# A change to a kernel

A Trainium2 kernel in raw Bass. Each change is traced through the code before it is run; then its result is given, and at the end why.

## The inputs

The reference program's inputs, by name, type and shape:

~~~text
x: float32 [4, 128, 512]
ctx_512: float32 [4, 2048, 256]
L0_xattn_Wq: float32 [512, 512]
L0_xattn_bq: float32 [512]
L0_xattn_Wk: float32 [256, 512]
L0_xattn_bk: float32 [512]
L0_xattn_Wv: float32 [256, 512]
L0_xattn_bv: float32 [512]
L0_attn_D: float32 [512]
L0_attn_Lambda_re: float32 [64]
L0_attn_Lambda_im: float32 [64]
L0_attn_log_dt: float32 [512]
L0_attn_W_re: float32 [512, 64]
L0_attn_W_im: float32 [512, 64]
L0_ffn_w_gate: float32 [512, 8]
L0_ffn_b_gate: float32 [8]
L0_ffn_W1: float32 [8, 512, 2048]
L0_ffn_b1: float32 [8, 2048]
L0_ffn_W2: float32 [8, 2048, 512]
L0_ffn_b2: float32 [8, 512]
~~~

## The kernel

This version passes the check below. Parts that the changes do not touch are left out, as marked.

~~~python
from contextlib import ExitStack
import concourse.bass as bass
from concourse import mybir
F32 = mybir.dt.float32
F32R = mybir.dt.float32r
I32 = mybir.dt.int32
U32 = mybir.dt.uint32
ALU = mybir.AluOpType
ACT = mybir.ActivationFunctionType
AX = mybir.AxisListType.X
P = 128
NB, LQ, D = 4, 128, 512
LK, DC = 2048, 256
NS = 64
NE, DM = 8, 2048
DCH, CCH, MCH = D // P, DC // P, DM // P
KCH = LK // P
NQ = 4
# ... lines 19 to 34 stand in the diff
TABLES = {}
_at = 0
for _name, _n in (("ident", P), ("ones", P), ("cos_f", P), ("sin_f", P), ("cos_t", P), ("sin_t", P),
                  ("pick", P + BL - 1), ("own", HG), ("token", NB), ("earlier", P), ("iota", P), ("blocks", NB), ("rank_e", NE),
                  ("before_e", (NE + 1) * NE)):
# ... lines 40 to 46 stand in the diff
T0, T1, T2, O_BANK = 4, 5, 6, 7
H_BANK, T_BANK, Y_BANK = (4, 5), (6, 7), 0
FILLS = [(S_BANK[d], ("wqk", d)) for d in range(DCH)]
FILLS += [((T0, T1, T2, O_BANK)[b], ("xnT", b)) for b in range(NB)] + [(S_BANK[3], ("bias",))]
# ... lines 51 to 72 left out
def perceiver_layer(nc, x, ctx, ctx_turned, wq_t, wkb_t, bkq, wv, bv, log_dt, w_ri, lam, d_skip,
                    w_gate, b_gate, w1, b1, w2, b2, times, tables, out):
    sorted_rows = nc.dram_tensor("sorted_rows", ((NB + 1) * P, D + 2), F32, kind="Internal").ap()
    with ExitStack() as stack:
        def sb(name, shape, dt=F32):
            return stack.enter_context(nc.sbuf_tensor(name, shape, dt))
        def sem(name):
            return stack.enter_context(nc.semaphore(name))
        bank = stack.enter_context(nc.psum_tensor("bank", [P, 8, 512], F32))
# ... lines 82 to 91 stand in the diff
        hbuf = sb("hbuf", [P, 1024])
        late = sb("late", [P, 5 * D])
        kfreq = late[:, 0:2 * D].rearrange("p (k h) -> p k h", k=2)
        wri = late[:, 2 * D:4 * D].rearrange("p (k h) -> p k h", k=2)
        dt_sb = late[:, 4 * D:5 * D]
        xs_t = late[:].rearrange("p (c n) -> p c n", c=DCH)
        small_at = next_at()
        small = sb("small", [P, 1024])
        tab = sb("tab", [P, TABLE_COLS])
# ... lines 101 to 105 left out
        ident, ones = table("ident"), table("ones")
# ... lines 107 to 131 left out
        def steps_of(first, last):
            return slice(HG * first, HG * last)
        wk_at = 4 * D - DCH * WK
        wk_sb = late[:, wk_at:4 * D].rearrange("p (e c) -> p e c", e=DCH)
        spectra = [[half[:, i * D:(i + 1) * D] for i in range(4)] for half in (work[:, 2048:4096], probs)]
        xn2_t = wri[:, 1, :].rearrange("p (c n) -> p c n", c=DCH)
        wv_sb = hbuf[:].rearrange("p (c n) -> p c n", c=CCH)
        round_v = small[:].rearrange("p (a h) -> p a h", h=D)
        by_group = small[:].rearrange("p (g n) -> p g n", n=2 * HG)
# ... lines 141 to 158 stand in the diff
        _next = [0]
        def col(n):
            _next[0] += n
            assert _next[0] <= COLS
            return cols[:, _next[0] - n:_next[0]]
        lam_c, decay, times_c = col(2), col(1), col(AH + BL + 3)
        step_l, phase_c = times_c[:, 0:AH + BL], times_c[:, AH + BL:]
        step_mag, step_ph = col(AH + BL), step_l
        bn6, mv = col(6), col(2 * NB)
        rstd, var_eps, m_half = col(NB), col(NB), col(NB)
        bkq_sb = col(2 * DCH).rearrange("p (e k) -> p e k", k=2)
        bkq_prod, bkq_sum = col(DCH), col(1)
        qbias, wqb, q_bk = col(3), col(DCH), col(NB)
        row_stats, nbias = col(2 * NB * NQ), col(NB)
        qmax, rsum = row_stats[:, 0:NB * NQ], row_stats[:, NB * NQ:]
# ... lines 174 to 179 stand in the diff
            return tab[:, rt0 + i:rt0 + i + n]
        lmax = route(0, 4)
        lsub = route(4, 32).rearrange("p (b e) -> p b e", e=NE)
# ... lines 183 to 187 left out
        prob = x_ext[:, :, D:D + 1].rearrange("p b o -> p (b o)")
# ... lines 189 to 191 left out
        nwin = tab[:, rt1 + 32:rt1 + 40]
# ... lines 193 to 201 left out
        win_i = icols[:, 0:NE + 1]
        off_i = icols[:, 9:17]
# ... lines 204 to 207 left out
        filled = [sem(f"bank{k}_filled") for k in range(8)]
        drained = [sem(f"bank{k}_drained") for k in range(8)]
        place_loaded = [sem(f"place{k}_loaded") for k in range(NSLOT)]
# ... lines 211 to 218 left out
        b2_loaded = [sem(f"b2_{i}_loaded") for i in range(NB2)]
# ... lines 220 to 232 left out
        xn1_ready, bkq_ready, rmax_ready = sem("xn1_ready"), sem("bkq_ready"), sem("rmax_ready")
        u_ready, xn2_ready = sem("u_ready"), sem("xn2_ready")
        xn2_hi_ready, xn2_lo_ready = sem("xn2_hi_ready"), sem("xn2_lo_ready")
# ... lines 236 to 254 stand in the diff
            b, n = FILL_NO[what]
            eng.wait_ge(filled[b], n)
        def after_read(eng, what):
            b, n = FILL_NO[what]
            eng.wait_ge(drained[b], n)
        def may_fill(eng, what):
            b, n = FILL_NO[what]
            if n > 1:
                eng.wait_ge(drained[b], n - 1)
            return bank[:, b, :]
        def did_fill(ins, what):
            ins.then_inc(filled[FILL_NO[what][0]], 1)
        def may_read(eng, what):
            after_fill(eng, what)
            return bank[:, FILL_NO[what][0], :]
        def did_read(ins, what):
            ins.then_inc(drained[FILL_NO[what][0]], 1)
        def sorted_tokens(eng, c, copy):
# ... lines 273 to 307 stand in the diff
            sp.dma_start(dt_sb, log_dt.partition_broadcast(P)).then_inc(params_loaded, 16)
            sp.dma_start(wk_sb, wkb_t.rearrange("(e p) c -> p e c", p=P)).then_inc(qk_loaded, 16)
            def load_wq(d):
                sp.dma_start(wq_sb[:, :, d * P:(d + 1) * P],
                             wq_t[:, d * P:(d + 1) * P].rearrange("(e p) c -> p e c", p=P)).then_inc(wq_loaded[d], 16)
            def load_x(b):
                sp.dma_start(x_sb[:, b, :], x[b * P:(b + 1) * P, :]).then_inc(x_loaded[b], 16)
# ... lines 315 to 322 left out
            sp.dma_start(tab[:], tables).then_inc(tab_loaded, 16)
            def load_turned(b):
                sp.dma_start(ctx_t[b], ctx_turned[b].rearrange("(c p) n -> p c n", p=P)) \
                    .then_inc(place_loaded[2 * (b % 2)], 16)
            def load_context(b):
                sp.dma_start(ring[:, 2 * (b % 2) + 1, :], ctx[b].rearrange("(p k) c -> p (k c)", p=P)) \
                    .then_inc(place_loaded[2 * (b % 2) + 1], 16)
            load_turned(0)
            load_context(0)
            sp.dma_start(wv_sb, wv.rearrange("(c p) n -> p c n", p=P)).then_inc(wv_loaded, 16)
# ... lines 333 to 335 left out
            sp.dma_start(wri, w_ri.rearrange("k n h -> n k h")).then_inc(wri_loaded, 16)
            sp.dma_start(d_sb, d_skip).then_inc(d_loaded, 16)
            after_fill(sp, ("s", 0, NQ - 1))
            load_turned(2)
            after_fill(sp, ("s", 1, NQ - 1))
            load_turned(3)
            after_fill(sp, ("pv", 0))
            load_context(2)
            after_fill(sp, ("pv", 1))
# ... lines 345 to 351 stand in the diff
                else:
                    src = w2[e].rearrange("(m p) n -> p m n", p=P)[:, (u - 2) * 8:(u - 1) * 8, :]
                    dst = place.rearrange("p (m n) -> p m n", m=8)
# ... lines 355 to 382 stand in the diff
            act.dma_start(lam_c, lam).then_inc(params_loaded, 16)
            act.dma_start(times_c, times).then_inc(params_loaded, 16)
            act.dma_start(bkq_sb, bkq.rearrange("(e p) k -> p e k", p=P)).then_inc(bkq_loaded, 16)
            act.dma_start(wg_sb[:], w_gate.rearrange("(c p) e -> p c e", p=P)).then_inc(gate_loaded, 16)
            act.dma_start(bg_sb[:], b_gate.partition_broadcast(P)).then_inc(gate_loaded, 16)
# ... lines 388 to 401 left out
            def a_sines(i):
                act.wait_ge(a_phase_ready, 2 * i + 2)
                sines = a_tab[:, :, steps_of(max(4 * i, 1), 4 * i + 4)]
                act.activation(sines, sines, ACT.Sin, scale=-TWO_PI).then_inc(a_sin_ready, 1)
            def b_sines(i):
                act.wait_ge(b_turned_ready, 2 * i + 2)
                sines = b_sin1[:, max(4 * i, 1):4 * i + 4, :]
                act.activation(sines, sines, ACT.Sin, scale=-TWO_PI).then_inc(b_sin_ready, 1)
                act.wait_ge(half_ready, 2)
                sines = b_sin2[:, max(4 * i, 1):4 * i + 4, :]
                act.activation(sines, sines, ACT.Sin, scale=-TWO_PI, bias=quarter).then_inc(b_sin_ready, 1)
# ... lines 413 to 436 left out
            def softmax_exp(b, j):
# ... lines 438 to 442 left out
                did_read(act.activation(probs[:, j * 512:(j + 1) * 512], src, ACT.Exp,
                                        bias=nbias[:, b:b + 1], accum_out=rsum[:, NQ * b + j:NQ * b + j + 1]),
# ... lines 445 to 450 left out
            def a_magnitudes(first, last):
                act.wait_ge(step_mag_ready, 1)
                for step in range(first, last):
# ... lines 454 to 457 left out
                    ins = act.activation(a_mags[i][:, :, steps_of(k, k + 1)], heads(dt_sb), ACT.Exp,
                                         scale=step_mag[:, step:step + 1])
# ... lines 460 to 524 left out
            act.activation(pick_r[:], table("pick"), ACT.Identity).then_inc(pick_ready, 1)
# ... lines 526 to 534 left out
            def rows_high(b):
                act.wait_ge(xn2_ready, b + 1)
                act.activation(xn2_hi[b], xn2[:, b, :], ACT.Identity).then_inc(xn2_hi_ready, 1)
# ... lines 538 to 540 left out
            after_fill(act, ("k3", 1))
            act.dma_start(b1_sb, b1).then_inc(bias_loaded, 16)
            act.wait_ge(lsub_ready, 1)
            act.activation(lexp, lsub, ACT.Exp).then_inc(lexp_ready, 1)
            act.wait_ge(windows_ready, 2)
            bounds = [act.value_load(win_i[0:1, e:e + 1], min_val=0, max_val=MAXW) for e in range(2)]
# ... lines 547 to 616 stand in the diff
            def link(ins):
                steps[0] += 1
                ins.then_inc(dve_step, 1)
                dve.wait_ge(dve_step, steps[0])
            dve.memset(m_half, -0.5).then_inc(half_ready, 1)
            dve.memset(quarter, TWO_PI / 4).then_inc(half_ready, 1)
            dve.wait_ge(dt_ready, 2)
            dve.tensor_scalar(step_mag, step_l, decay, -1.0, ALU.mult, ALU.mult).then_inc(step_mag_ready, 1)
            dve.tensor_scalar(step_ph, step_l, lam_c[:, 1:2], 1.0 / TWO_PI, ALU.mult, ALU.mult) \
                .then_inc(step_ph_ready, 1)
            def phases(turns, whole, n, ready):
# ... lines 628 to 631 left out
                dve.tensor_tensor(turns, whole, turns, ALU.subtract).then_inc(ready, 1)
            def a_phases(i):
                first, last = max(2 * i, 1), 2 * i + 2
                phases(a_tab[:, :, steps_of(first, last)], by_group[:, :, steps_of(0, last - first)], i + 1, a_phase_ready)
            def b_phases(i):
                first, last = max(2 * i, 1), 2 * i + 2
                phases(b_sin1[:, first:last, :], round_v[:, 0:last - first, :], AH // 2 + i + 1, b_phase_ready)
            def b_turned(i):
                dve.wait_ge(b_phase_ready, i + 1)
                dve.wait_ge(rows_sent, 32)
                here = b_sin1[:, max(2 * i, 1):2 * i + 2, :]
                dve.scalar_tensor_tensor(out=b_sin2[:, max(2 * i, 1):2 * i + 2, :], in0=here, scalar=-0.25, in1=here,
                                         op0=ALU.is_lt, op1=ALU.add).then_inc(b_turned_ready, 1)
# ... lines 645 to 669 left out
            dve.tensor_reduce(bkq_sum, bkq_prod, AX, ALU.add).then_inc(bkq_ready, 1)
# ... lines 671 to 691 left out
            def row_bias(b):
                link(dve.tensor_reduce(rmax, qmax[:, NQ * b:NQ * b + NQ], AX, ALU.max))
                link(dve.tensor_tensor(rmax_q, rmax, q_bk[:, b:b + 1], ALU.add))
                dve.tensor_tensor(nbias[:, b:b + 1], q_bk[:, b:b + 1], rmax_q, ALU.subtract).then_inc(rmax_ready, 1)
            def a_table(i):
# ... lines 697 to 699 left out
                rows = a_tab[:, :, steps_of(4 * i + first, 4 * i + 4)]
                dve.tensor_tensor(rows, rows, a_mags[i][:, :, steps_of(first, 4)], ALU.mult).then_inc(a_mags_used, 1)
# ... lines 702 to 709 left out
            def b_sum(i):
                rows = fine(i)
                return dve.tensor_tensor(b_sin1[:, rows, :], b_sin1[:, rows, :], b_sin2[:, rows, :], ALU.add)
            def b_table(i):
                rows = fine(i)
# ... lines 715 to 724 left out
                did_read(dve.tensor_tensor(dst, src[:, :, :, two, :], own, ALU.mult), ("k1", f))
# ... lines 726 to 735 left out
                did_read(dve.tensor_copy(k_time, src), ("k2",))
# ... lines 737 to 871 left out
            def rows_low(b):
                dve.wait_ge(xn2_hi_ready, b + 1)
                dve.wait_ge(xn2_ready, b + 1)
                dve.tensor_tensor(xn2_lo[b], xn2[:, b, :], xn2_hi[b], ALU.subtract).then_inc(xn2_lo_ready, 1)
# ... lines 876 to 893 left out
            dve.tensor_tensor(lsub, logits, per_e(lmax), ALU.subtract).then_inc(lsub_ready, 1)
# ... lines 895 to 898 left out
            for b in range(NB):
                link(dve.tensor_tensor(seq_before[:, b + 1, :], seq_before[:, b, :], seq_counts[:, b, :], ALU.add))
            counts = seq_before[:, NB, :]
            did_read(dve.tensor_tensor(slot_e, seq_before[:, 0:NB, :], ranks, ALU.add), ("route",))
# ... lines 903 to 909 stand in the diff
            link(dve.tensor_reduce(slot, slot_e, AX, ALU.add))
            link(dve.tensor_tensor(slot_k, slot.unsqueeze(2).to_broadcast([P, NB, NB]),
                                   table("blocks").unsqueeze(1).to_broadcast([P, NB, NB]), ALU.subtract))
            for b in range(NB):
                dve.tensor_tensor(onehot[:, b, :].rearrange("p (k s) -> p k s", k=NB),
                                  table("iota").unsqueeze(1).to_broadcast([P, NB, P]),
                                  slot_k[:, b, :].unsqueeze(2).to_broadcast([P, NB, P]), ALU.is_equal) \
                    .then_inc(onehot_ready, 1)
            link(dve.tensor_scalar(nwin, nwin, ROUND, None, ALU.add))
            link(dve.tensor_scalar(nwin, nwin, ROUND, None, ALU.subtract))
            link(dve.tensor_tensor(cum_prod, before, nwin.unsqueeze(1).to_broadcast([P, NE + 1, NE]), ALU.mult))
            link(dve.tensor_reduce(cum9, cum_prod, AX, ALU.add))
            dve.tensor_copy(win_i, cum9).then_inc(windows_ready, 1)
# ... lines 923 to 992 stand in the diff
                tiles = slice(0, NB) if k == 1 else slice((k - 2) % NB, (k - 2) % NB + 1)
                pool.wait_ge(var_ready, k)
                pool.tensor_tensor(rstd[:, tiles], var_eps[:, tiles], m_half[:, tiles], ALU.pow) \
# ... lines 996 to 999 left out
            for i in range(2):
                rows = slice(i * P // 2, (i + 1) * P // 2)
                pool.dma_start(sorted_rows[NB * P:, :][rows], pad_rows[rows]).then_inc(rows_sent, 16)
# ... lines 1003 to 1007 left out
            for b in range(NB):
                pool.wait_ge(xn1_ready, b + 1)
                pool.dma_start(x_sb[:, b, :], bv.partition_broadcast(P), accum_op=ALU.add).then_inc(bias_added_to[b], 16)
            for k in range(1, 2 * NB + 1):
                inverse_root(k + 1)
            pool.wait_ge(rows_ready, 2)
            pool.wait_ge(prob_ready, 1)
            for b in range(NB):
                pool.indirect_dma_start(sorted_rows, bass.IndirectOffsetOnAxis(ap=row_i[:, b:b + 1], axis=0),
# ... lines 1017 to 1041 stand in the diff
                return slice(c * P, (c + 1) * P)
            def keep_warm(n, row):
                for _ in range(n):
                    pe.matmul(bank[:, O_BANK, 0:row.shape[1]], row[:, 0:P], row, start=True, stop=True)
# ... lines 1046 to 1085 left out
            def scores(b, j):
                dst = may_fill(pe, ("s", b, j))
                if j == 0:
                    pe.wait_ge(place_loaded[2 * (b % 2)], 16 * (b // 2 + 1))
# ... lines 1090 to 1101 left out
            def probs_context(b, quarters=range(NQ)):
                for j in quarters:
                    if j == 0:
                        may_fill(pe, ("pv", b))
                        pe.wait_ge(place_loaded[2 * (b % 2) + 1], 16 * (b // 2 + 1))
# ... lines 1107 to 1119 left out
            def kernel_in_time():
# ... lines 1121 to 1124 left out
                pe.wait_ge(k_hi_ready, K1 // 2)
                for half in (k_hi, k_lo):
                    if half is k_lo:
                        pe.wait_ge(k_lo_ready, K1 // 2)
# ... lines 1129 to 1234 left out
            def sorting(c, batches):
                for b in batches:
                    dst = may_fill(pe, ("xs", c)) if b == 0 else bank[:, S_BANK[c], :]
                    pe.wait_ge(onehot_ready, b + 1)
                    pe.wait_ge(xn2_lo_ready, b + 1)
                    pe.matmul(dst, xn2_hi[b][:, col_slice(c)], onehot[:, b, :], start=b == 0, stop=False)
                    ins = pe.matmul(dst, xn2_lo[b][:, col_slice(c)], onehot[:, b, :], start=False, stop=b == NB - 1)
                if b == NB - 1:
                    did_fill(ins, ("xs", c))
# ... lines 1244 to 1287 stand in the diff
                pe.wait_ge(drained[b], FILL_COUNT[b])
# ... lines 1289 to 1307 stand in the diff
    def put(name, value):
        lo, hi = TABLES[name]
# ... lines 1310 to 1312 left out
    put("ident", np.eye(P))
# ... lines 1314 to 1370 left out
~~~

## The check

Each version is built for the chip and then run in the instruction-level simulator with its race detector on. The run must end, and the outputs must be finite and agree with the reference within bounds. A version can fail by a data race, a semaphore race, a deadlock, NaN or inf, wrong values, a read of memory that it has not written, or a refusal by the build. The simulator fills memory that was never written with NaN and refuses most reads of bytes that still belong to an earlier tile.

## Change 1, to the kernel above

~~~diff
--- before.py
+++ after.py
@@ -19,16 +19,15 @@
 KPQ = KCH // NQ
 AH, BL = 16, 8
 HG = P // AH
-MAXW = NE + (NB * LQ - NE) // P
-HB_CH = 4
+CT = 4
+TW = P // CT
+MAXW = NE + (NB * LQ - NE) // TW
 NB2 = 2
-NSLOT = 8
-NSPLIT = 4
-BLOCKS = (("h", 0), ("h", 1), ("h", 2), ("o", 0), ("h", 3), ("o", 1), ("o", 2), ("o", 3))
-PARTS = 2 * len(BLOCKS)
-WHOLE = (6, 14, 15)
-HALVED = PARTS - len(WHOLE)
+RING = 10
+NSLOT = RING + 1
 UNITS = 4
+HN = 1024 // CT
+HC = HN // P
 EPS = 1e-5
 ROUND = 1.5 * 2.0 ** 23
 TWO_PI = 6.283185307179586
@@ -40,7 +39,7 @@
     TABLES[_name] = (_at, _at + _n)
     _at += _n
 TABLE_COLS = _at
-COLS = 148
+COLS = 152
 K1 = 16
 WK = DC + 4
 S_BANK = [0, 1, 2, 3]
@@ -82,10 +81,12 @@
         def next_at():
             return -(-nc.sbuf_base // 32) * 32
         ring_at = next_at()
-        ring = sb("ring", [P, NSLOT + 2, 4096])
+        ring = sb("ring", [P, RING, 4096])
         x_ext = sb("x_ext", [P, NB, D + 2])
         x_sb = x_ext[:, :, 0:D]
-        x_rows_w = x_ext[:, 0, :]
+        x_rows_w = x_ext[0:TW, 0, :]
+        y_part = [x_ext[0:TW, k, 0:D] for k in (1, 2)]
+        y_sum = x_ext[0:TW, 3, 0:D]
         work_at = next_at()
         work = sb("work", [P, 4096])
         hbuf_at = next_at()
@@ -141,18 +142,16 @@
         pad_rows = work[:, 0:D + 2]
         k_time = small[:, 0:D]
         b1_sb = small[:, 0:NE * MCH].rearrange("p (e c) -> p e c", e=NE)
-        y_out = small[:, 512:1024]
-        b2_sb = [work[:, i * D:(i + 1) * D] for i in range(NB2)]
-        hid = [work[:, 2048 + i * D:2560 + i * D] for i in range(2)]
-        w_hi = nc.alloc_sbuf_tensor_at("w_hi", [P, NSPLIT, 2, 512], F32R, offset=ring_at + NSLOT * 16384)
-        w_lo = nc.alloc_sbuf_tensor_at("w_lo", [P, NSPLIT, 2, 512], F32R, offset=ring_at + (NSLOT + 1) * 16384)
-        x_hi = nc.alloc_sbuf_tensor_at("x_hi", [P, DCH, P], F32R, offset=work_at + 3072 * 4)
-        x_lo = nc.alloc_sbuf_tensor_at("x_lo", [P, DCH, P], F32R, offset=work_at + 3584 * 4)
+        xw = small[:, NE * MCH:NE * MCH + DCH * TW].rearrange("p (c n) -> p c n", c=DCH)
+        y_out = small[0:TW, 512:1024]
+        b2_sb = [tab[0:TW, P + i * D:P + (i + 1) * D] for i in range(NB2)]
+        hid = [hbuf[:, i * HN:(i + 1) * HN] for i in range(2)]
+        h_t = [hbuf[:, (2 + i) * HN:(3 + i) * HN].rearrange("p (c j n) -> p c j n", c=HC, j=CT) for i in range(2)]
+        w_hi = nc.alloc_sbuf_tensor_at("w_hi", [P, 4, 2, 512], F32R, offset=ring_at + 8 * 16384)
+        w_lo = nc.alloc_sbuf_tensor_at("w_lo", [P, 4, 2, 512], F32R, offset=ring_at + 9 * 16384)
         k_hi = w_hi[:].rearrange("p a b n -> p (a b) n")
         k_lo = nc.alloc_sbuf_tensor_at("k_lo", [P, BL, D], F32R, offset=ring_at + 6 * 16384)
         pick_r = nc.alloc_sbuf_tensor_at("pick_r", [P, P + BL - 1], F32R, offset=small_at + 512 * 4)
-        h_hi = nc.alloc_sbuf_tensor_at("h_hi", [P, 2, HB_CH, P], F32R, offset=hbuf_at)
-        h_lo = nc.alloc_sbuf_tensor_at("h_lo", [P, 2, HB_CH, P], F32R, offset=work_at + 1024 * 4)
         xn2_hi = [w_hi[:, 2 + b // 2, b % 2, :] for b in range(NB)]
         xn2_lo = [w_lo[:, 2 + b // 2, b % 2, :] for b in range(NB)]
         onehot = nc.alloc_sbuf_tensor_at("onehot", [P, NB, D], F32R, offset=work_at)
@@ -174,6 +173,8 @@
         rmax, rmax_q, rtot = col(1), col(1), col(1)
         quarter = col(1)
         spare = row_stats
+        row_cols = col(3)[0:TW]
+        row_prob, row_token, out_token = row_cols[:, 0:1], row_cols[:, 1:2].bitcast(U32), row_cols[:, 2:3].bitcast(U32)
         logits = tab[:, TABLES["pick"][0]:TABLES["pick"][0] + NB * NE].rearrange("p (b e) -> p b e", e=NE)
         rt0 = TABLES["cos_f"][0]
         def route(i, n):
@@ -236,19 +237,20 @@
         hot_ready, lsub_ready, lexp_ready = sem("hot_ready"), sem("lsub_ready"), sem("lexp_ready")
         windows_ready, rows_ready = sem("windows_ready"), sem("rows_ready")
         onehot_ready, pad_ready = sem("onehot_ready"), sem("pad_ready")
-        x_hi_ready, xw_ready = sem("x_hi_ready"), sem("xw_ready")
-        parts_used = sem("parts_used")
-        hi_ready, lo_ready = sem("hi_ready"), sem("lo_ready")
-        h_copied = [sem(f"h{p}_copied") for p in range(2)]
-        t_filled = [sem(f"t{p}_filled") for p in range(2)]
-        h_relu = [sem(f"h{p}_relu") for p in range(2)]
-        h_hi_ready = [sem(f"h{p}_hi_ready") for p in range(2)]
-        h_lo_ready = [sem(f"h{p}_lo_ready") for p in range(2)]
-        y_copied, y_added, rows_sent = sem("y_copied"), sem("y_added"), sem("rows_sent")
+        xw_ready = sem("xw_ready")
+        stages_done = sem("stages_done")
+        h_copied = [sem(f"h{s}_copied") for s in range(2)]
+        t_filled = [sem(f"t{s}_filled") for s in range(2)]
+        h_biased = [sem(f"h{s}_biased") for s in range(2)]
+        h_relu = [sem(f"h{s}_relu") for s in range(2)]
+        y_part_ready, y_summed = sem("y_part_ready"), sem("y_summed")
+        send_turn, rows_sent = sem("send_turn"), sem("rows_sent")
         sorted_sent, prob_ready = sem("sorted_sent"), sem("prob_ready")
-        x_rows_loaded, x_rows_ready = sem("x_rows_loaded"), sem("x_rows_ready")
+        x_rows_loaded, x_rows_used = sem("x_rows_loaded"), sem("x_rows_used")
         def weight_place(j):
-            return (0, 2, 1, 3, 4, 5, 7, 6)[j % NSLOT]
+            return (0, 2, 1, 3, 4, 5, 7, 6, 8, 9, 10)[j % NSLOT]
+        def weight_room(j):
+            return ring[:, weight_place(j), :] if weight_place(j) < RING else work[:]
         def weight_count(j):
             return j // NSLOT + (3 if weight_place(j) < NB else 1)
         def after_fill(eng, what):
@@ -273,35 +275,12 @@
             src = may_read(eng, ("xs", c))
             did_read(copy(xs_t[:, c, 0:NB * P], src), ("xs", c))
         def window_row(offset, i):
-            return nc.s_assert_within(offset + i * P, 0, NB * P,
+            return nc.s_assert_within(offset + i * TW, 0, NB * P,
                                       skip_runtime_bounds_check_because="windows cover only the tokens there are")
-        def unit_of(e, n):
-            what, i = BLOCKS[n // 2]
-            return UNITS * e + (0 if what == "h" else 2) + i // 2
-        def weight_part(e, n):
-            what, i = BLOCKS[n // 2]
-            g = n % 2
-            half = ring[:, weight_place(unit_of(e, n)), :]
-            if what == "h":
-                half = half.rearrange("p (d m) -> p d m", d=DCH)
-                return half[:, 2 * g:2 * g + 2, (i % 2) * 512:(i % 2 + 1) * 512]
-            m = HB_CH * (i % 2) + 2 * g
-            return half.rearrange("p (m n) -> p m n", m=8)[:, m:m + 2, :]
-        def wait_block(eng, w, what, i):
-            back = i < 0
-            n = 2 * BLOCKS.index((what, i % 4)) + 2
-            eng.wait_ge(parts_used, PARTS * w + n + (0 if back else PARTS))
-        def halved(n):
-            return n + 1 - len([m for m in WHOLE if m <= n])
-        def block_may_copy(eng, p, w, k):
-            wait_block(eng, w, "h", 2 * k + p)
-            if p == 0 or k == 1:
-                eng.wait_ge(h_lo_ready[p], 2 * w + k + 1 if p == 0 else w + 2)
-            before = 2 * k + p - 2
-            if not {2 * BLOCKS.index(("o", before % 4)) + g for g in range(2)}.isdisjoint(WHOLE):
-                wait_block(eng, w, "o", before)
-        def block_may_relu(eng, p, w, k):
-            eng.wait_ge(t_filled[p], 2 * w + k + 2)
+        def first_layer(e, s):
+            return weight_room(UNITS * e + s).rearrange("p (d m) -> p d m", d=DCH)
+        def second_layer(e, s):
+            return weight_room(UNITS * e + 2 + s).rearrange("p (m n) -> p m n", m=8)
         block = stack.enter_context(nc.Block())
         @block.sync
         def _(sp):
@@ -345,7 +324,7 @@
             load_context(3)
             def load_unit(j):
                 e, u = divmod(j, UNITS)
-                place = ring[:, weight_place(j), :]
+                place = weight_room(j)
                 if u < 2:
                     src = w1[e].rearrange("(d p) m -> p d m", p=P)[:, :, u * 1024:(u + 1) * 1024]
                     dst = place.rearrange("p (d m) -> p d m", d=DCH)
@@ -355,28 +334,29 @@
                 sp.dma_start(dst, src).then_inc(place_loaded[weight_place(j)], 16)
             for j in range(NSLOT):
                 after_fill(sp, (("s", 2, NQ - 1), ("s", 3, NQ - 1), ("pv", 2), ("pv", 3), ("k1", K1 - 1), ("k1", K1 - 1),
-                                ("k1", K1 - 1), ("k2",))[j])
+                                ("k1", K1 - 1), ("k2",), ("xs", DCH - 1), ("xs", DCH - 1),
+                                ("xs", DCH - 1))[j])
                 load_unit(j)
             sp.wait_ge(windows_ready, 1)
+            sp.wait_ge(rows_ready, 2)
+            sp.wait_ge(prob_ready, 1)
             last = [sp.value_load(win_i[0:1, e + 1:e + 2], min_val=0, max_val=MAXW) for e in range(NE)]
             def load_b2(e):
-                sp.dma_start(b2_sb[e % NB2], b2[e].partition_broadcast(P)).then_inc(b2_loaded[e % NB2], 16)
+                sp.dma_start(b2_sb[e % NB2], b2[e].partition_broadcast(TW)).then_inc(b2_loaded[e % NB2], 16)
             def next_b2(e):
-                sp.wait_ge(y_added, last[e] + 1)
+                sp.wait_ge(x_rows_used, last[e] + 1)
                 sp.wait_ge(b2_loaded[e % NB2], 16 * (e // NB2 + 1))
                 load_b2(e + NB2)
-            after_fill(sp, ("xs", DCH - 1))
             for e in range(NB2):
                 load_b2(e)
             for j in range(NSLOT, NE * UNITS):
                 e, u = divmod(j - NSLOT, UNITS)
                 if u == 0 and e > 0:
                     next_b2(e - 1)
-                block = BLOCKS.index(("h" if u < 2 else "o", 2 * (u % 2) + 1))
-                sp.wait_ge(parts_used, PARTS * last[e] + 2 * block + 2)
+                sp.wait_ge(stages_done, UNITS * last[e] + u + 1)
                 sp.wait_ge(place_loaded[weight_place(j)], 16 * (weight_count(j) - 1))
                 load_unit(j)
-            for e in range((NE * UNITS - NSLOT) // UNITS - 1, NE - NB2):
+            for e in range((NE * UNITS - 1 - NSLOT) // UNITS, NE - NB2):
                 next_b2(e)
         @block.scalar
         def _(act):
@@ -547,70 +527,39 @@
             offset = act.value_load(off_i[0:1, 0:1], min_val=0, max_val=NB * P)
             for c in range(0, DCH, 2):
                 sorted_tokens(act, c, lambda dst, src: act.activation(dst, src, ACT.Identity))
-            def split_high(e, w, n):
-                unit = unit_of(e, n)
-                act.wait_ge(place_loaded[weight_place(unit)], 16 * weight_count(unit))
-                act.wait_ge(parts_used, PARTS * (w + 1) + n - NSPLIT + 1)
-                if n == 2:
-                    after_fill(act, ("xs", DCH - 1))
-                act.activation(w_hi[:, n % NSPLIT, :, :], weight_part(e, n), ACT.Identity).then_inc(hi_ready, 1)
-            def outputs_copy(w):
-                act.wait_ge(parts_used, PARTS * w + PARTS)
-                act.wait_ge(rows_sent, 16 * w + 16)
+            def load_rows(first_row, w):
+                act.wait_ge(x_rows_used, w + 1)
                 act.wait_ge(sorted_sent, 16 * NB)
-                act.wait_ge(x_rows_ready, w + 1)
-                act.activation(y_out, bank[:, Y_BANK, :], ACT.Identity, scale=x_rows_w[:, D:D + 1]).then_inc(y_copied, 1)
-            def block_copy(w, k):
-                block_may_copy(act, 0, w, k)
-                act.activation(hid[0], bank[:, H_BANK[0], :], ACT.Identity).then_inc(h_copied[0], 1)
-            def block_relu(e, w, k):
-                block_may_relu(act, 0, w, k)
-                for i in range(HB_CH):
-                    m = 2 * HB_CH * k + i
-                    ins = act.activation(hid[0][:, i * P:(i + 1) * P], bank[:, T_BANK[0], i * P:(i + 1) * P], ACT.Relu,
-                                         bias=b1_sb[:, e, m:m + 1])
-                ins.then_inc(h_relu[0], 1)
-            def block_high(w, i):
-                p, k = i % 2, i // 2
-                act.wait_ge(h_relu[p], 2 * w + k + 2)
-                wait_block(act, w, "o", i - 2 if p == 0 else i - 4)
-                act.activation(h_hi[:, p, :, :], hid[p].rearrange("p (m s) -> p m s", m=HB_CH), ACT.Identity) \
-                    .then_inc(h_hi_ready[p], 1)
+                act.dma_start(x_rows_w, sorted_rows[bass.ds(first_row, TW), :]).then_inc(x_rows_loaded, 16)
+            def outputs_moved(w):
+                act.wait_ge(stages_done, UNITS * w + UNITS)
+                act.wait_ge(sorted_sent, 16 * NB)
+                for k in range(1, CT):
+                    act.wait_ge(y_summed, CT * w + (CT, CT - 1, CT + 2)[k - 1])
+                    act.activation(y_part[(k - 1) % 2], bank[k * TW:(k + 1) * TW, Y_BANK, :], ACT.Identity) \
+                        .then_inc(y_part_ready, 1)
+            def hidden_copied(w, s):
+                act.wait_ge(stages_done, UNITS * w + UNITS + 1 + s)
+                act.activation(hid[s], bank[:, H_BANK[s], 0:HN], ACT.Identity).then_inc(h_copied[s], 1)
             act.wait_ge(bias_loaded, 16)
             act.wait_ge(rows_sent, 32)
+            for c in range(DCH):
+                after_read(act, ("xs", c))
+            act.wait_ge(pad_ready, 1)
             for e in range(NE):
                 if e > 0:
                     bounds.append(act.value_load(win_i[0:1, e + 1:e + 2], min_val=0, max_val=MAXW))
                     offset = act.value_load(off_i[0:1, e:e + 1], min_val=0, max_val=NB * P)
                 with act.If(bounds[e] < bounds[e + 1]):
                     with act.Fori(bounds[e], bounds[e + 1]) as w:
-                        split_high(e, w, 0)
-                        for c in range(DCH):
-                            after_read(act, ("xs", c))
-                        act.wait_ge(pad_ready, 1)
-                        x_win = xs_t[:, :, bass.ds(window_row(offset, w - bounds[e]), P)]
-                        act.activation(x_hi[:], x_win, ACT.Identity).then_inc(x_hi_ready, 1)
-                        for n in range(1, 4):
-                            split_high(e, w, n)
-                        outputs_copy(w)
-                        for n in range(4, 6):
-                            split_high(e, w, n)
-                        block_copy(w, 0)
-                        for n in (7,):
-                            split_high(e, w, n)
-                        block_relu(e, w, 0)
-                        block_high(w, 0)
-                        for n in range(8, 10):
-                            split_high(e, w, n)
-                        block_high(w, 1)
-                        for n in range(10, 12):
-                            split_high(e, w, n)
-                        block_copy(w, 1)
-                        for n in range(12, 14):
-                            split_high(e, w, n)
-                        block_relu(e, w, 1)
-                        block_high(w, 2)
-            outputs_copy(bounds[NE])
+                        first_row = window_row(offset, w - bounds[e])
+                        act.wait_ge(stages_done, UNITS * w + 2)
+                        act.activation(xw, xs_t[:, :, bass.ds(first_row, TW)], ACT.Identity).then_inc(xw_ready, 1)
+                        outputs_moved(w)
+                        load_rows(first_row, w)
+                        hidden_copied(w, 0)
+                        hidden_copied(w, 1)
+            outputs_moved(bounds[NE])
         @block.vector
         def _(dve):
             steps = [0]
@@ -903,7 +852,7 @@
             before = table("before_e").rearrange("p (e f) -> p e f", f=NE)
             link(dve.tensor_tensor(cum_prod, before, counts.unsqueeze(1).to_broadcast([P, NE + 1, NE]), ALU.mult))
             link(dve.tensor_reduce(off9, cum_prod, AX, ALU.add))
-            dve.tensor_scalar(nwin, counts, P / 2 - 0.5, 1.0 / P, ALU.add, ALU.mult)
+            dve.tensor_scalar(nwin, counts, TW / 2 - 0.5, 1.0 / TW, ALU.add, ALU.mult)
             after_read(dve, ("route",))
             link(dve.tensor_tensor(slot_e, slot_e, off9[:, 0:NE].unsqueeze(1).to_broadcast([P, NB, NE]), ALU.add))
             link(dve.tensor_tensor(slot_e, slot_e, hot, ALU.mult))
@@ -923,70 +872,61 @@
             dve.tensor_copy(off_i, off9[:, 0:NE]).then_inc(windows_ready, 1)
             dve.tensor_copy(row_i, slot).then_inc(rows_ready, 1)
             dve.tensor_copy(token, table("token")).then_inc(rows_ready, 1)
-            one_ahead = [*h_copied, *t_filled, *h_relu, *h_lo_ready, y_added, x_rows_ready]
-            for i, s in enumerate(one_ahead + PARTS * [parts_used]):
+            dve.memset(row_cols, 0.0).then_inc(x_rows_used, 1)
+            one_ahead = UNITS * [stages_done] + CT * [y_summed]
+            for i, s in enumerate(one_ahead):
                 dve.memset(spare[:, i:i + 1], 0.0).then_inc(s, 1)
             dve.wait_ge(lexp_ready, 1)
             link(dve.tensor_reduce(psum_e, lexp, AX, ALU.add))
             dve.reciprocal(prob, psum_e).then_inc(prob_ready, 1)
             dve.memset(xs_t[:, :, NB * P:], 0.0).then_inc(pad_ready, 1)
             dve.wait_ge(windows_ready, 2)
-            bounds = [dve.value_load(win_i[0:1, 0:1], min_val=0, max_val=MAXW)]
-            bounds.append(dve.value_load(win_i[0:1, 1:2], min_val=0, max_val=MAXW))
-            offset = dve.value_load(off_i[0:1, 0:1], min_val=0, max_val=NB * P)
+            bounds = [dve.value_load(win_i[0:1, e:e + 1], min_val=0, max_val=MAXW) for e in range(2)]
             for c in range(1, DCH, 2):
                 sorted_tokens(dve, c, dve.tensor_copy)
             dve.wait_ge(bias_loaded, 16)
-            def block_copy(w, k):
-                block_may_copy(dve, 1, w, k)
-                dve.tensor_copy(hid[1], bank[:, H_BANK[1], :]).then_inc(h_copied[1], 1)
-            def block_relu(e, w, k):
-                block_may_relu(dve, 1, w, k)
-                for i in range(HB_CH):
-                    m = HB_CH * (2 * k + 1) + i
-                    ins = dve.tensor_scalar(hid[1][:, i * P:(i + 1) * P], bank[:, T_BANK[1], i * P:(i + 1) * P],
-                                            b1_sb[:, e, m:m + 1], 0.0, ALU.add, ALU.max)
-                ins.then_inc(h_relu[1], 1)
-            def block_low(w, i):
-                p, k = i % 2, i // 2
-                dve.wait_ge(h_hi_ready[p], 2 * w + k + 1 if p == 0 else w + 1)
-                dve.tensor_tensor(h_lo[:, p, :, :], hid[p].rearrange("p (m s) -> p m s", m=HB_CH), h_hi[:, p, :, :],
-                                  ALU.subtract).then_inc(h_lo_ready[p], 1)
-            def low_part(e, w, n):
-                dve.wait_ge(hi_ready, HALVED * w + halved(n))
-                dve.tensor_tensor(w_lo[:, n % NSPLIT, :, :], weight_part(e, n), w_hi[:, n % NSPLIT, :, :],
-                                  ALU.subtract).then_inc(lo_ready, 1)
-            def bias_added(e, w):
+            after_read(dve, ("xs", 0))
+            def hidden_relu(e, w, s):
+                bias = b1_sb[:, e, 8 * s:8 * s + 8].rearrange("p (j c) -> p c j", j=CT).unsqueeze(3)
+                dve.wait_ge(t_filled[s], w + 1)
+                src = bank[:, T_BANK[s], 0:HN].rearrange("p (c j n) -> p c j n", c=HC, j=CT)
+                dve.tensor_tensor(h_t[s], src, bias.to_broadcast([P, HC, CT, TW]), ALU.add).then_inc(h_biased[s], 1)
+                dve.wait_ge(h_biased[s], w + 1)
+                dve.tensor_scalar(h_t[s], h_t[s], 0.0, None, ALU.max).then_inc(h_relu[s], 1)
+            def outputs_summed(w):
+                dve.wait_ge(rows_sent, 16 * w + 16)
+                dve.tensor_copy(out_token, row_token)
+                for k in range(CT):
+                    dve.wait_ge(y_summed, CT * w + CT + k)
+                    if k == 0:
+                        dve.wait_ge(sorted_sent, 16 * NB)
+                        dve.wait_ge(stages_done, UNITS * w + UNITS)
+                        src = bank[0:TW, Y_BANK, :]
+                    else:
+                        dve.wait_ge(y_part_ready, (CT - 1) * w + k)
+                        src = y_part[(k - 1) % 2]
+                    dve.scalar_tensor_tensor(out=y_out if k == CT - 1 else y_sum, in0=src, scalar=row_prob, in1=y_sum,
+                                             op0=ALU.mult, op1=ALU.add).then_inc(y_summed, 1)
+            def rows_biased(e, w):
+                dve.wait_ge(y_summed, CT * w + 2 * CT)
                 dve.wait_ge(x_rows_loaded, 16 * w + 16)
                 dve.wait_ge(b2_loaded[e % NB2], 16 * (e // NB2 + 1))
-                dve.scalar_tensor_tensor(out=x_rows_w[:, 0:D], in0=b2_sb[e % NB2], scalar=x_rows_w[:, D:D + 1],
-                                         in1=x_rows_w[:, 0:D], op0=ALU.mult, op1=ALU.add).then_inc(x_rows_ready, 1)
+                dve.tensor_copy(row_prob, x_rows_w[:, D:D + 1])
+                dve.tensor_copy(row_token, x_rows_w[:, D + 1:D + 2].bitcast(U32))
+                dve.scalar_tensor_tensor(out=y_sum, in0=b2_sb[e % NB2], scalar=x_rows_w[:, D:D + 1],
+                                         in1=x_rows_w[:, 0:D], op0=ALU.mult, op1=ALU.add).then_inc(x_rows_used, 1)
             for e in range(NE):
                 if e > 0:
                     bounds.append(dve.value_load(win_i[0:1, e + 1:e + 2], min_val=0, max_val=MAXW))
-                    offset = dve.value_load(off_i[0:1, e:e + 1], min_val=0, max_val=NB * P)
                 with dve.If(bounds[e] < bounds[e + 1]):
                     with dve.Fori(bounds[e], bounds[e + 1]) as w:
-                        x_win = xs_t[:, :, bass.ds(window_row(offset, w - bounds[e]), P)]
-                        low_part(e, w, 0)
-                        dve.wait_ge(x_hi_ready, w + 1)
-                        dve.tensor_tensor(x_lo[:], x_win, x_hi[:], ALU.subtract).then_inc(xw_ready, 1)
-                        for n in (1, 2, 3, 4, 5, 7):
-                            low_part(e, w, n)
-                        block_copy(w, 0)
-                        block_low(w, 0)
-                        block_relu(e, w, 0)
-                        for n in range(8, 10):
-                            low_part(e, w, n)
-                        block_low(w, 1)
-                        for n in range(10, 12):
-                            low_part(e, w, n)
-                        block_copy(w, 1)
-                        for n in range(12, 14):
-                            low_part(e, w, n)
-                        block_low(w, 2)
-                        block_relu(e, w, 1)
-                        bias_added(e, w)
+                        dve.wait_ge(x_rows_used, w + 1)
+                        outputs_summed(w)
+                        hidden_relu(e, w, 0)
+                        hidden_relu(e, w, 1)
+                        rows_biased(e, w)
+            dve.wait_ge(x_rows_used, bounds[NE] + 1)
+            outputs_summed(bounds[NE])
         @block.gpsimd
         def _(pool):
             def inverse_root(k):
@@ -1017,25 +957,16 @@
                                         x_ext[:, b, :], None).then_inc(sorted_sent, 16)
             pool.wait_ge(sorted_sent, 16 * NB)
             pool.wait_ge(windows_ready, 2)
-            bounds = [pool.value_load(win_i[0:1, 0:1], min_val=0, max_val=MAXW)]
-            for e in range(NE):
-                bounds.append(pool.value_load(win_i[0:1, e + 1:e + 2], min_val=0, max_val=MAXW))
-                offset = pool.value_load(off_i[0:1, e:e + 1], min_val=0, max_val=NB * P)
-                with pool.If(bounds[e] < bounds[e + 1]):
-                    with pool.Fori(bounds[e], bounds[e + 1]) as w:
-                        first_row = window_row(offset, w - bounds[e])
-                        pool.wait_ge(y_copied, w + 1)
-                        pool.wait_ge(rows_sent, 16 * w + 32)
-                        pool.dma_start(x_rows_w, sorted_rows[bass.ds(first_row, P), :]).then_inc(x_rows_loaded, 16)
-                        pool.wait_ge(x_rows_ready, w + 2)
-                        pool.wait_ge(y_copied, w + 2)
-                        pool.tensor_tensor(y_out, y_out, x_rows_w[:, 0:D], ALU.add).then_inc(y_added, 1)
-                        pool.wait_ge(y_added, w + 2)
-                        pool.tensor_tensor(rstd, m_half, m_half, ALU.mult)
-                        pool.indirect_dma_start(out, bass.IndirectOffsetOnAxis(ap=x_rows_w[:, D + 1:D + 2].bitcast(U32), axis=0),
-                                                y_out, None, bounds_check=NB * LQ - 1, oob_is_err=False) \
-                            .then_inc(rows_sent, 16)
-            pool.wait_ge(rows_sent, 16 * bounds[NE] + 32)
+            windows = pool.value_load(win_i[0:1, NE:NE + 1], min_val=0, max_val=MAXW)
+            pool.tensor_tensor(rstd, m_half, m_half, ALU.mult).then_inc(send_turn, 1)
+            with pool.Fori(0, windows) as w:
+                pool.wait_ge(y_summed, CT * w + 3 * CT)
+                pool.wait_ge(rows_sent, 16 * w + 32)
+                pool.wait_ge(send_turn, w + 1)
+                pool.tensor_tensor(rstd, m_half, m_half, ALU.mult).then_inc(send_turn, 1)
+                pool.indirect_dma_start(out, bass.IndirectOffsetOnAxis(ap=out_token, axis=0), y_out, None,
+                                        bounds_check=NB * LQ - 1, oob_is_err=False).then_inc(rows_sent, 16)
+            pool.wait_ge(rows_sent, 16 * windows + 32)
         @block.tensor
         def _(pe):
             def col_slice(c):
@@ -1244,44 +1175,38 @@
             for batches in (range(0, 2), range(2, NB)):
                 for c in range(DCH):
                     sorting(c, batches)
-            def products(e, w, what, i, dst, rows, start, stop, low_rows, high_rows):
-                for g in range(2):
-                    n = 2 * BLOCKS.index((what, i)) + g
-                    if n in WHOLE:
-                        unit = unit_of(e, n)
+            def hidden(e, w, s, chunks):
+                unit = UNITS * e + s
+                for d in chunks:
+                    if d == 0:
                         pe.wait_ge(place_loaded[weight_place(unit)], 16 * weight_count(unit))
-                        terms = [(hid[i % 2][:, col_slice(2 * g + c)], weight_part(e, n)[:, c, :]) for c in range(2)]
-                    else:
-                        high_rows()
-                        pe.wait_ge(hi_ready, HALVED * w + halved(n))
-                        terms = [(rows(x, 2 * g + c), part[:, n % NSPLIT, c, :])
-                                 for x, part in ((0, w_hi), (1, w_hi), (0, w_lo)) for c in range(2)]
-                    for q, (kept, moved) in enumerate(terms):
-                        if n not in WHOLE and q == 2:
-                            low_rows()
-                        if n not in WHOLE and q == 4:
-                            pe.wait_ge(lo_ready, HALVED * w + halved(n))
-                        ins = pe.matmul(dst, kept, moved,
-                                        start=start and g == 0 and q == 0, stop=stop and g == 1 and q == len(terms) - 1)
-                    ins.then_inc(parts_used, 1)
-            def hidden(e, w, i):
-                p, k = i % 2, i // 2
-                pe.wait_ge(h_copied[p], 2 * w + k + 1)
-                products(e, w, "h", i, bank[:, H_BANK[p], :], lambda x, d: (x_hi, x_lo)[x][:, d, :], True, True,
-                         lambda: pe.wait_ge(xw_ready, w + 1), lambda: pe.wait_ge(x_hi_ready, w + 1))
-            def turn_hidden(w, i):
-                p, k = i % 2, i // 2
-                pe.wait_ge(h_copied[p], 2 * w + k + 2)
-                pe.wait_ge(h_relu[p], 2 * w + k + 1)
-                for c in range(HB_CH):
-                    ins = pe.transpose(bank[:, T_BANK[p], col_slice(c)], hid[p][:, col_slice(c)], ident)
-                ins.then_inc(t_filled[p], 1)
-            def output(e, w, i):
-                p, k = i % 2, i // 2
-                low = 2 * w + k + 2 if p == 0 else w + 2
-                pe.wait_ge(h_relu[p], 2 * w + k + 2)
-                products(e, w, "o", i, bank[:, Y_BANK, :], lambda x, c: (h_hi, h_lo)[x][:, p, c, :], i == 0, i == 3,
-                         lambda: pe.wait_ge(h_lo_ready[p], low), lambda: pe.wait_ge(h_hi_ready[p], low - 1))
+                        if s == 0:
+                            pe.wait_ge(xw_ready, w + 1)
+                    for j in range(CT):
+                        ins = pe.matmul(bank[j * TW:(j + 1) * TW, H_BANK[s], 0:HN], xw[:, d, :],
+                                        first_layer(e, s)[:, d, j * HN:(j + 1) * HN], start=d == 0, stop=d == DCH - 1)
+                if d == DCH - 1:
+                    ins.then_inc(stages_done, 1)
+            def turn_hidden(w, s):
+                pe.wait_ge(h_copied[s], w + 1)
+                for c in range(HC):
+                    ins = pe.transpose(bank[:, T_BANK[s], col_slice(c)], hid[s][:, col_slice(c)], ident)
+                ins.then_inc(t_filled[s], 1)
+            def output(e, w, s, chunks):
+                unit = UNITS * e + 2 + s
+                for c in chunks:
+                    if c == 0:
+                        pe.wait_ge(place_loaded[weight_place(unit)], 16 * weight_count(unit))
+                        pe.wait_ge(h_relu[s], w + 1)
+                        if s == 0:
+                            pe.wait_ge(y_summed, CT * w + CT + 1)
+                            pe.wait_ge(y_part_ready, (CT - 1) * w + CT - 1)
+                    for j in range(CT):
+                        ins = pe.matmul(bank[j * TW:(j + 1) * TW, Y_BANK, :], h_t[s][:, c, j, :],
+                                        second_layer(e, s)[:, HC * j + c, :],
+                                        start=s == 0 and c == 0, stop=s == 1 and c == HC - 1)
+                if c == HC - 1:
+                    ins.then_inc(stages_done, 1)
             pe.wait_ge(windows_ready, 2)
             bounds = [pe.value_load(win_i[0:1, e:e + 1], min_val=0, max_val=MAXW) for e in range(NE + 1)]
             for b in range(8):
@@ -1289,19 +1214,14 @@
             for e in range(NE):
                 with pe.If(bounds[e] < bounds[e + 1]):
                     with pe.Fori(bounds[e], bounds[e + 1]) as w:
-                        hidden(e, w, 0)
-                        hidden(e, w, 1)
+                        hidden(e, w, 0, (0, 1, 2, 3))
+                        hidden(e, w, 1, (0, 1))
                         turn_hidden(w, 0)
-                        hidden(e, w, 2)
+                        hidden(e, w, 1, (2, 3))
+                        output(e, w, 0, (0,))
                         turn_hidden(w, 1)
-                        pe.wait_ge(y_copied, w + 1)
-                        output(e, w, 0)
-                        hidden(e, w, 3)
-                        turn_hidden(w, 2)
-                        output(e, w, 1)
-                        turn_hidden(w, 3)
-                        output(e, w, 2)
-                        output(e, w, 3)
+                        output(e, w, 0, (1,))
+                        output(e, w, 1, (0, 1))
 def shape_tables():
     import numpy as np
     t = np.zeros((P, TABLE_COLS), np.float32)
~~~

### Trace

1. Hunks in order.
 - Constants: `CT=4`, `TW=32`, `MAXW=8+504//32=23`, `RING=10`, `NSLOT=11`, `HN=256`, `HC=2`. `COLS` goes from 148 to 152.
 - Buffers: `ring` keeps 10 places. `x_ext[0:32]` gives `x_rows_w`, two `y_part` and `y_sum`. `xw` and `y_out` lie in `small`, `b2_sb` in `tab` columns 128..1151, `hid` and `h_t` in `hbuf`.
 - `row_cols` takes three columns.
 - Semaphores are replaced; place 10 is `work`.
 - SP: 11 first loads, new waits, new reuse waits.
 - ACT, DVE, Pool and PE: the window loop is rewritten for 32 rows and four column tiles.

2. Space. The ring was `NSLOT + 2` = 10 places and is still 10, and `cols` grows 16 bytes per partition. The printed `col` calls sum to 147 with the new three; hidden calls may add some, but the former total was at most 148, so at most 151 of 152. The new views reuse allocated memory: `hid` plus `h_t` is 4·256 = 1024, exactly `hbuf`; `xw` is `small` 128..255, between `b1_sb` (0..127) and `y_out` (512..1023).

3. First loads. Places 8 and 9 are `w_hi` and `w_lo`, holding `xn2_hi` and `xn2_lo`; place 10 is `work`, holding `onehot`. Their last readers are the sorting matmuls. `after_fill(sp, ("xs", DCH - 1))` is met by the last of them, and the Trainium skill's TensorE page says matmuls complete in program order. `pad_rows` in `work` was sent earlier (`dve.wait_ge(rows_sent, 32)` in `b_turned`). Place 10 has count 1, then 2 for unit 21.

4. Does `load_b2` overwrite live tables? From the table list: ident 0..127, ones 128.., cos_f 256.., pick 768..902, token 911.., earlier 915.., iota 1043..1170. So `b2_sb` covers routing scratch, logits, token and most of iota.
 - iota is read by the `onehot` writes, which precede xs, already awaited.
 - `table("token")` is closed by `sp.wait_ge(rows_ready, 2)`.
 - `lsub` and `lexp` are closed by `prob_ready`, whose reciprocal follows the reduction through a link.
 - `nwin`, `off9` and `slot` are read before `prob_ready` on the strict-FIFO VectorE.
 - `ident` stays outside. The definition of `icols` is left out; its place cannot be checked.

5. Counts of `stages_done`. Four memsets start it at 4, and each window adds hidden 0, hidden 1, output 0, output 1.
 - `xw` for window w waits 4w+2: w=0 needs 2; w=1 needs 6 = 4+2, hidden 1 of window 0, the last reader of `xw`.
 - `hidden_copied(w, s)` waits 4w+5+s, exactly that window's stage.
 - `outputs_moved(w)` waits 4w+4, all of window w−1.
 - Could PE increments mix with the memsets? PE first waits for `drained`, which includes VectorE's `sorted_tokens`, issued after them. ACT does so with `after_read`, and SP with `prob_ready`. The order is fixed.

6. Weight reuse. Unit j takes the place of j−11 = 4e+u and waits `UNITS * last[e] + u + 1`. Window last[e]−1 gives 4+4(last−1)+u+1, the same number. With last[e]=0 the wait is at most 4, met by the memsets. For j=11..31, e runs 0..5; `next_b2(0..4)` loads 2..6 and the tail range (20//4=5, 6) loads 7. Before `next_b2(e-1)` units through 4e+10 are loaded, so expert e−1 can finish: no cycle.

7. Pipeline of the partial outputs, `y_summed` starting at 4. Window w's sums bring it to 4w+5..4w+8.
 - ACT k=1 waits 4w+4 (the former k=3 has read `y_part[0]`), k=2 waits 4w+3 (former k=2), k=3 waits 4w+6 (this window's k=1).
 - VectorE k waits `y_part_ready` 3w+k.
 - PE before overwriting bank 0 waits `y_summed` 4w+5 and `y_part_ready` 3w+3, so quadrant 0 and quadrants 1 to 3 are read.
 - ACT and VectorE read bank 0 together, but in different quadrants, which the skill's PSUM page says runs clean.
 - At w=0 bank 0 holds finite xs data, `row_prob` is 0 from `memset(row_cols, 0.0)`, and this dummy sum is never sent.

8. Does the send lag correctly? Pool w waits `y_summed` 4w+12, the end of `outputs_summed(w+1)`. `rows_sent` is 32 after the pad rows; `outputs_summed(2)` waits 48, after send 0. The last send, W−1, waits 4W+8, and the trailing `outputs_summed(bounds[NE])` reaches 4W+8. `out_token` is rewritten only after the previous send's full increment; `row_token` is ordered by `x_rows_used`. Sends are serial, so a row belonging to the next expert is overwritten later by its own window.

9. Rows. `load_rows` waits `x_rows_used` w+1, the last reader of `x_rows_w`, plus `sorted_sent` 64. ACT waited `rows_sent` 32 for the pad rows; the largest read ends at row 544, within 640. `rows_biased` overwrites `y_sum` after `y_summed` 4w+8. `x_ext` blocks 1..3 are written only after `sorted_sent`.

10. Indices. H partition j·32+n, column q stands for hidden unit 1024s+256j+q. After the transpose, chunk c gives 128(8s+2j+c)+p. The bias view `(j c) -> p c j` picks 8s+2j+c, and `second_layer[:, HC * j + c]` picks 2j+c of the half: consistent. The four `y` quadrants are then summed.

11. PE legality. Outputs start at partitions 0, 32, 64, 96 with M=32, and N is 256 or 512 fp32, one bank. `start` falls on the first matmul of each quadrant, and the skill's zero region is bank × quadrants written, so j=1 does not clear j=0. All row groups are the full 128, so no two row tiles meet in a bank.

12. Reuse inside the loop. T bank: PE waited `h_relu[s]` in the previous output. `h_t`: VectorE waits `t_filled` w+1, issued after the last output's matmuls. `hid`: ACT waits for the new hidden stage, after the old transpose. H bank: PE waited `h_copied` in the previous turn. In-place relu waits `h_biased`. The bias operand has three free dims, within the 3-D patterns of `tensor_tensor`. Each VectorE op has at most one PSUM tensor, and its SBUF inputs start at partition 0.

13. Window count: counts 0, 1, 32, 33 give 0.48, 0.52, 1.48, 1.52, rounding to 0, 1, 1, 2. Pool's `rstd` scratch writes are chained by `send_turn`, and earlier `rstd` readers precede `windows_ready`.

14. Weighing: no fault found. The riskiest new access is the `b2_sb` load over routing tables in `tab`, closed by `sp.wait_ge(rows_ready, 2)` with `sp.wait_ge(prob_ready, 1)`. The residual doubt is the unprinted placement of `icols` and late readers of `tab`. The forecast is a pass.

Verdict before the run: it passes the check (chance of passing: 77 in 100).

### Result

The version passed the check. It also gave the right result on a Trainium2 chip.

## Why change 1 passed

A near version failed with a data race:

~~~text
PsumBankConflict: PSUM bank conflict (core 0): DVE READ(bank) and the earlier Activation READ(bank) both use PSUM bank 0, partitions 0-31, and nothing orders them: the earlier instruction is Activation instruction #126 and engine DVE is only synchronized with Activation instructions through #125.
Prior Instruction I-612 : ACT Activation wait:S[bank0_filled]>=13 out=[dt.float32@late_set:[[2560, 128], [1, 512]]] in=[dt.float32@bank_set:[[4096, 128], [1, 512]], 0, 1, 0] func=ActivationFunctionType.Identity  update:S[bank0_drained]++1
[cut]
~~~

From that version to this one:

~~~diff
--- before.py
+++ after.py
@@ -244,6 +244,6 @@
         h_biased = [sem(f"h{s}_biased") for s in range(2)]
         h_relu = [sem(f"h{s}_relu") for s in range(2)]
-        y_moved, y_part_ready, y_summed = sem("y_moved"), sem("y_part_ready"), sem("y_summed")
-        y_ready, rows_sent = sem("y_ready"), sem("rows_sent")
+        y_part_ready, y_summed = sem("y_part_ready"), sem("y_summed")
+        send_turn, rows_sent = sem("send_turn"), sem("rows_sent")
         sorted_sent, prob_ready = sem("sorted_sent"), sem("prob_ready")
         x_rows_loaded, x_rows_used = sem("x_rows_loaded"), sem("x_rows_used")
@@ -886,4 +886,5 @@
                 sorted_tokens(dve, c, dve.tensor_copy)
             dve.wait_ge(bias_loaded, 16)
+            after_read(dve, ("xs", 0))
             def hidden_relu(e, w, s):
                 bias = b1_sb[:, e, 8 * s:8 * s + 8].rearrange("p (j c) -> p c j", j=CT).unsqueeze(3)
@@ -899,4 +900,5 @@
                     dve.wait_ge(y_summed, CT * w + CT + k)
                     if k == 0:
+                        dve.wait_ge(sorted_sent, 16 * NB)
                         dve.wait_ge(stages_done, UNITS * w + UNITS)
                         src = bank[0:TW, Y_BANK, :]
@@ -957,8 +959,10 @@
             pool.wait_ge(windows_ready, 2)
             windows = pool.value_load(win_i[0:1, NE:NE + 1], min_val=0, max_val=MAXW)
+            pool.tensor_tensor(rstd, m_half, m_half, ALU.mult).then_inc(send_turn, 1)
             with pool.Fori(0, windows) as w:
                 pool.wait_ge(y_summed, CT * w + 3 * CT)
                 pool.wait_ge(rows_sent, 16 * w + 32)
-                pool.tensor_tensor(rstd, m_half, m_half, ALU.mult)
+                pool.wait_ge(send_turn, w + 1)
+                pool.tensor_tensor(rstd, m_half, m_half, ALU.mult).then_inc(send_turn, 1)
                 pool.indirect_dma_start(out, bass.IndirectOffsetOnAxis(ap=out_token, axis=0), y_out, None,
                                         bounds_check=NB * LQ - 1, oob_is_err=False).then_inc(rows_sent, 16)
~~~

The easiest break is PSUM bank 0. `Y_BANK` is 0 and `S_BANK[0]` is 0, and `sorted_tokens(act, c, ...)` at c = 0 reads all 128 partitions of that bank. At w = 0, `outputs_summed` reads `bank[0:TW, Y_BANK, :]` on VectorE. Its waits there are met without that copy: `stages_done` 4 and `y_summed` 4 come from memsets, and `sorted_sent` comes from Pool's scatters. The line that orders the pair is `after_read(dve, ("xs", 0))`.

The near version lacks it. Its message names the ACT Identity copy out of bank 0 into `late` (row stride 2560 = 5·D), which increments `bank0_drained`, against a DVE read of partitions 0-31; that read is likely the k = 0 sum of `outputs_summed(0)`. DVE had seen ACT only through #125, and the copy is #126.

The deciding rule is in the message and in the Trainium skill's PSUM page: two engines on one bank and quadrant with nothing ordering them collide, reads against reads included. The kernel before the change was safe because ACT read `Y_BANK` itself in `outputs_copy`, after its own copy. The near version on a chip: not run; the skill page says such a collision raises an error and returns wrong data.

The trace in hindsight. The risk that mattered was not closed: step 7 says ACT and VectorE read bank 0 "but in different quadrants". That holds for `outputs_moved` (partitions 32-127) but leaves out ACT's `xs` copy at c = 0, which covers 0-127. Step 7 also notes that bank 0 holds xs data at w = 0, yet no step cites `after_read(dve, ("xs", 0))`. Steps 5 to 9 recount correctly: 4w+2, 4w+5 to 4w+8, 4W+8, 544 of 640. Step 9's `sorted_sent` and step 13's `send_turn` are real guards. Step 13's claim about earlier `rstd` readers and step 4's `icols` rest on left-out lines; the pass answers the `icols` doubt for this input. Step 14 ranked the `b2_sb` load above the bank 0 read.

To carry over. When a change moves a PSUM read to another engine, list the last reads of that bank by every engine before the loop, and find the wait that orders each with the first trip, even where primed semaphores let that trip start early.
